# Reordering of the pipelined step across the DMA queue, TensorE, ScalarE and VectorE: stack loads, q-part stores, routing logits and output turns

A Trainium2 kernel in raw Bass, reviewed for correctness before it was run.

## The reference

~~~python
import numpy as np
import jax
import jax.numpy as jnp
def _softmax(x, axis=-1):
    return jax.nn.softmax(x, axis=axis)
def _gelu(x):
    return jax.nn.gelu(x, approximate=True)
def _silu(x):
    return jax.nn.silu(x)
def _sigmoid(x):
    return jax.nn.sigmoid(x)
def _layernorm(x, axis=-1, eps=1e-05):
    m = jnp.mean(x, axis=axis, keepdims=True)
    v = jnp.var(x, axis=axis, keepdims=True)
    return (x - m) / jnp.sqrt(v + eps)
def _scatter_add(tgt, idx, src, axis=0):
    return tgt.at[idx].add(src)
def _segment_sum(src, seg, n):
    return jax.ops.segment_sum(src, seg, n)
kernel_name = 'mk_xattn_ffn_d1_seqx_r4_3fc444'
def setup_inputs(seed: int=0):
    np.random.seed(seed)
    _w = jnp.asarray
    def _rec_inputs():
        import jax
        import jax.numpy as jnp
        _rk = jax.random.key(seed)
        x = -1.394e-06 + 0.9999 * jax.random.normal(jax.random.fold_in(_rk, 1), (128, 128, 256), jnp.float32)
        _lenS = 128 - jax.random.randint(jax.random.fold_in(_rk, 7), (128,), 0, max(1, 128 // 4) + 1, jnp.int32)
        _lenS2 = 128 - jax.random.randint(jax.random.fold_in(_rk, 8), (128,), 0, max(1, 128 // 4) + 1, jnp.int32)
        _ctx_1024P = jax.random.normal(jax.random.fold_in(_rk, 11), (128, 16, 256), jnp.float32)
        _ctx_1024c = jax.random.dirichlet(jax.random.fold_in(_rk, 511), 0.3 * jnp.ones((16,), jnp.float32), (128, 128))
        _ctx_1024t = jnp.einsum('bsk,bkd->bsd', _ctx_1024c, _ctx_1024P)
        _ctx_1024t = _ctx_1024t * jax.lax.rsqrt(jnp.mean(jnp.square(_ctx_1024t)) + 1e-12) * 0.953939
        ctx_1024 = -0.000292821 + 1.00034 * (_ctx_1024t + 0.3 * jax.random.normal(jax.random.fold_in(_rk, 611), (128, 128, 256), jnp.float32))
        return (x, ctx_1024)
    x, ctx_1024 = _rec_inputs()
    def _L0_xattn_setup():
        import jax, jax.numpy as jnp
        import numpy as np
        B, N, T = (2, 512, 512)
        ENC, DEC, HID = (256, 256, 256)
        HEADS = 16
        DH = HID // HEADS
        HALF = DH // 2
        LAMBDA_INIT = 0.8
        key = jax.random.key(seed)
        ks = jax.random.split(key, 9)
        s = 0.02
        return {'encoder_feature': jax.random.normal(ks[0], (B, N, ENC), jnp.float32), 'decoder_feature': jax.random.normal(ks[1], (B, T, DEC), jnp.float32), 'Wq': jax.random.normal(ks[2], (HID, DEC), jnp.float32) * s, 'Wk': jax.random.normal(ks[3], (HID, ENC), jnp.float32) * s, 'Wv': jax.random.normal(ks[4], (HID, ENC), jnp.float32) * s, 'lambda_q1': jax.random.normal(ks[5], (HALF,), jnp.float32) * 0.1, 'lambda_q2': jax.random.normal(ks[6], (HALF,), jnp.float32) * 0.1, 'lambda_k1': jax.random.normal(ks[7], (HALF,), jnp.float32) * 0.1, 'lambda_k2': jax.random.normal(ks[8], (HALF,), jnp.float32) * 0.1}
    _L0_xattn_all = _L0_xattn_setup()
    _L0_xattn_in = {k: v for k, v in _L0_xattn_all.items() if k in ('Wq', 'Wk', 'Wv', 'lambda_q1', 'lambda_q2', 'lambda_k1', 'lambda_k2')}
    del _L0_xattn_all
    def _L0_ffn_setup():
        import jax, jax.numpy as jnp
        import numpy as np
        H = 256
        M = 128
        E = 16
        TOP_K = 2
        SCALE = 2.5
        NORM_TOPK = True
        B, S = (1, 256)
        def _moe(x, gate_w, w_gate, w_up, w_down, ws_gate, ws_up, ws_down):
            T = x.shape[0]
            shared = jax.nn.silu(x @ ws_gate) * (x @ ws_up) @ ws_down
            scores = jax.nn.sigmoid(x.astype(jnp.float32) @ gate_w.T.astype(jnp.float32))
            topk_w, topk_idx = jax.lax.top_k(scores, TOP_K)
            if NORM_TOPK and TOP_K > 1:
                topk_w = topk_w / (topk_w.sum(-1, keepdims=True) + 1e-20)
            topk_w = topk_w * SCALE
            route = jnp.zeros((T, E), topk_w.dtype).at[jnp.arange(T)[:, None], topk_idx].set(topk_w)
            g = jnp.einsum('th,ehm->etm', x, w_gate)
            u = jnp.einsum('th,ehm->etm', x, w_up)
            eo = jnp.einsum('etm,emh->eth', jax.nn.silu(g) * u, w_down)
            routed = jnp.einsum('te,eth->th', route.astype(x.dtype), eo)
            return routed + shared
        key = jax.random.key(seed)
        ks = jax.random.split(key, 8)
        std = 0.02
        return {'hidden_states': jax.random.normal(ks[0], (B, S, H), jnp.float32), 'gate_w': jax.random.normal(ks[1], (E, H), jnp.float32) * std, 'w_gate': jax.random.normal(ks[2], (E, H, M), jnp.float32) * std, 'w_up': jax.random.normal(ks[3], (E, H, M), jnp.float32) * std, 'w_down': jax.random.normal(ks[4], (E, M, H), jnp.float32) * std, 'ws_gate': jax.random.normal(ks[5], (H, M), jnp.float32) * std, 'ws_up': jax.random.normal(ks[6], (H, M), jnp.float32) * std, 'ws_down': jax.random.normal(ks[7], (M, H), jnp.float32) * std}
    _L0_ffn_all = _L0_ffn_setup()
    _L0_ffn_in = {k: v for k, v in _L0_ffn_all.items() if k in ('gate_w', 'w_gate', 'w_up', 'w_down', 'ws_gate', 'ws_up', 'ws_down')}
    del _L0_ffn_all
    return {'x': x, 'ctx_1024': ctx_1024, 'L0_xattn_Wq': _L0_xattn_in['Wq'], 'L0_xattn_Wk': _L0_xattn_in['Wk'], 'L0_xattn_Wv': _L0_xattn_in['Wv'], 'L0_xattn_lambda_q1': _L0_xattn_in['lambda_q1'], 'L0_xattn_lambda_q2': _L0_xattn_in['lambda_q2'], 'L0_xattn_lambda_k1': _L0_xattn_in['lambda_k1'], 'L0_xattn_lambda_k2': _L0_xattn_in['lambda_k2'], 'L0_ffn_gate_w': _L0_ffn_in['gate_w'], 'L0_ffn_w_gate': _L0_ffn_in['w_gate'], 'L0_ffn_w_up': _L0_ffn_in['w_up'], 'L0_ffn_w_down': _L0_ffn_in['w_down'], 'L0_ffn_ws_gate': _L0_ffn_in['ws_gate'], 'L0_ffn_ws_up': _L0_ffn_in['ws_up'], 'L0_ffn_ws_down': _L0_ffn_in['ws_down']}
def reference(x, ctx_1024, L0_xattn_Wq, L0_xattn_Wk, L0_xattn_Wv, L0_xattn_lambda_q1, L0_xattn_lambda_q2, L0_xattn_lambda_k1, L0_xattn_lambda_k2, L0_ffn_gate_w, L0_ffn_w_gate, L0_ffn_w_up, L0_ffn_w_down, L0_ffn_ws_gate, L0_ffn_ws_up, L0_ffn_ws_down):
    import jax
    import jax.numpy as jnp
    def _L0_xattn_ref(encoder_feature, decoder_feature, Wq, Wk, Wv, lambda_q1, lambda_q2, lambda_k1, lambda_k2):
        import jax, jax.numpy as jnp
        import numpy as np
        B, N, T = (2, 512, 512)
        ENC, DEC, HID = (256, 256, 256)
        HEADS = 16
        DH = HID // HEADS
        HALF = DH // 2
        LAMBDA_INIT = 0.8
        b, n, _ = encoder_feature.shape
        _, t, _ = decoder_feature.shape
        hid = Wq.shape[0]
        dh = hid // HEADS
        half = dh // 2
        q = decoder_feature @ Wq.T
        k = encoder_feature @ Wk.T
        v = encoder_feature @ Wv.T
        q = q.reshape(b, t, 2 * HEADS, half).transpose(0, 2, 1, 3)
        k = k.reshape(b, n, 2 * HEADS, half).transpose(0, 2, 1, 3)
        v = v.reshape(b, n, HEADS, dh).transpose(0, 2, 1, 3)
        lam = jnp.exp(jnp.sum(lambda_q1 * lambda_k1)) - jnp.exp(jnp.sum(lambda_q2 * lambda_k2)) + LAMBDA_INIT
        scale = 1.0 / jnp.sqrt(jnp.float32(half))
        att = jax.nn.softmax(jnp.einsum('bhtd,bhnd->bhtn', q, k) * scale, axis=-1)
        att = att.reshape(b, HEADS, 2, t, n)
        att = att[:, :, 0] - lam * att[:, :, 1]
        out = jnp.einsum('bhtn,bhnd->bhtd', att, v)
        return out.transpose(0, 2, 1, 3).reshape(b, t, hid)
    def _L0_ffn_ref(hidden_states, gate_w, w_gate, w_up, w_down, ws_gate, ws_up, ws_down):
        import jax, jax.numpy as jnp
        import numpy as np
        H = 256
        M = 128
        E = 16
        TOP_K = 2
        SCALE = 2.5
        NORM_TOPK = True
        B, S = (1, 256)
        def _moe(x, gate_w, w_gate, w_up, w_down, ws_gate, ws_up, ws_down):
            T = x.shape[0]
            shared = jax.nn.silu(x @ ws_gate) * (x @ ws_up) @ ws_down
            scores = jax.nn.sigmoid(x.astype(jnp.float32) @ gate_w.T.astype(jnp.float32))
            topk_w, topk_idx = jax.lax.top_k(scores, TOP_K)
            if NORM_TOPK and TOP_K > 1:
                topk_w = topk_w / (topk_w.sum(-1, keepdims=True) + 1e-20)
            topk_w = topk_w * SCALE
            route = jnp.zeros((T, E), topk_w.dtype).at[jnp.arange(T)[:, None], topk_idx].set(topk_w)
            g = jnp.einsum('th,ehm->etm', x, w_gate)
            u = jnp.einsum('th,ehm->etm', x, w_up)
            eo = jnp.einsum('etm,emh->eth', jax.nn.silu(g) * u, w_down)
            routed = jnp.einsum('te,eth->th', route.astype(x.dtype), eo)
            return routed + shared
        b, s, h = hidden_states.shape
        x = hidden_states.reshape(-1, h)
        out = _moe(x, gate_w, w_gate, w_up, w_down, ws_gate, ws_up, ws_down)
        return out.reshape(b, s, h)
    x = x + _L0_xattn_ref(ctx_1024, _layernorm(x, axis=-1), L0_xattn_Wq, L0_xattn_Wk, L0_xattn_Wv, L0_xattn_lambda_q1, L0_xattn_lambda_q2, L0_xattn_lambda_k1, L0_xattn_lambda_k2)
    x = x + _L0_ffn_ref(_layernorm(x, axis=-1), L0_ffn_gate_w, L0_ffn_w_gate, L0_ffn_w_up, L0_ffn_w_down, L0_ffn_ws_gate, L0_ffn_ws_up, L0_ffn_ws_down)
    return x
_drawn_inputs = setup_inputs
def setup_inputs(seed=0):
    import zlib
    import numpy as np
    out = dict(_drawn_inputs(seed))
    spreads = {}
    factors = {'L0_xattn_Wq': 6.906,
     'L0_xattn_Wk': 6.917,
     'L0_xattn_lambda_q1': 8.0,
     'L0_xattn_lambda_q2': 8.0,
     'L0_xattn_lambda_k1': 8.0,
     'L0_xattn_lambda_k2': 6.544,
     'L0_ffn_gate_w': 2.865,
     'L0_ffn_w_gate': 2.703,
     'L0_ffn_w_up': 2.671,
     'L0_ffn_w_down': 2.67,
     'L0_ffn_ws_gate': 4.845,
     'L0_ffn_ws_up': 4.754,
     'L0_ffn_ws_down': 4.774}
    for name, (base, spread) in spreads.items():
        noise = np.random.default_rng([zlib.crc32(name.encode()), seed]).standard_normal(out[name].shape)
        drawn = base * np.exp(spread * noise) if base else spread * noise
        out[name] = jnp.asarray(drawn.astype(out[name].dtype))
    for name, factor in factors.items():
        out[name] = (out[name] * factor).astype(out[name].dtype)
    return out
~~~

## The kernel before

This version passed the check below.

Parts that the change does not touch are left out, as marked.

~~~python
from contextlib import ExitStack
import concourse.bass as bass
from concourse import mybir
ALU = mybir.AluOpType
ACT = mybir.ActivationFunctionType
AX = mybir.AxisListType
F32 = mybir.dt.float32
BF16 = mybir.dt.bfloat16
F32R = mybir.dt.float32r
U32 = mybir.dt.uint32
I32 = mybir.dt.int32
P = 128
HEADS = 16
SUB = 2 * HEADS
PARTS = 3
ROWS = 48
KROWS = ROWS + 2
CHUNK = 4
NCH = 2 * SUB // CHUNK
SLOT = 32
LAMBDA_INIT = 0.8
EPS = 1e-5
ROUTE_SCALE = 2.5
TOPK = 2
COMBINE_AT = (8, 13)
TURN_AT = (7, 12, 15)
class Step:
    def __init__(self, k, off, unroll=2):
        self.k, self.off, self.unroll = k, off, unroll
    def plus(self, n):
        return Step(self.k, self.off + n, self.unroll)
    def idx(self):
# ... lines 33 to 39 left out
def program(nc, x, ctxT, lq1, lk1, lq2, lk2, wqT, wkT, wvT, gate_wT, w_gu, w_dn, ws_gu, ws_dn, out):
    NB, _, D = x.shape
    NS = NB // 2
    T = NB * P
    E = gate_wT.shape[-1]
    NT = T // P + E
    E2 = TOPK * E
    REG = T + 2 * P
    N_FIRST = E // 2 * REG
    N_SECOND = (NT + E) * P
    DK = D // P
    SHH = SUB // 2
    DH = D // HEADS
    HALF = DH // 2
    SW = 2 * P
    HID = w_dn.shape[0]
    VW = 2 * HEADS * SLOT
    RW = 2 * D + 8
    C_POS, C_E, C_W, C_TOK = 2 * D, 2 * D + 2, 2 * D + 4, 2 * D + 6
    NOWHERE = 1 << 22
    RING = 16
# ... lines 61 to 63 left out
    stack_dram = nc.dram_tensor("stack_dram", (2, 2, 2 * PARTS, 2, 2, HALF, SHH, P), BF16, kind="Internal").ap()
    base_dram = nc.dram_tensor("base_dram", (N_FIRST, D), F32, kind="Internal").ap()
    rows_dram = nc.dram_tensor("rows_dram", (N_FIRST, RW - D), F32, kind="Internal").ap()
    rows2_dram = nc.dram_tensor("rows2_dram", (N_SECOND, RW), F32, kind="Internal").ap()
    out_rows = out.rearrange("b p d -> (b p) d")
    with ExitStack() as st:
        def sb(name, shape, dt=F32):
            return st.enter_context(nc.sbuf_tensor(name, shape, dt))
        def ps(name):
            return st.enter_context(nc.psum_tensor(name, [P, 512], F32))
        def sem(name):
            return st.enter_context(nc.semaphore(name))
# ... lines 76 to 220 left out
        SETUP = 34
        N_W = 10
        N_SPLIT = 3
        Q_RUNS, K_RUNS = ((0, 0, 3), (3, 0, 2), (5, 0, 1)), ((0, 0, 2), (2, 0, 2), (4, 0, 1), (5, 2, 1))
        PW_Q, PW_K = len(Q_RUNS) * 16, len(K_RUNS) * 16
        STK = 2 * 16
        MR = 2 * 16
        SCAT = 4 * 16
        ROW = (2 * 16, 16)
        BEFORE = (0, 2 * 16 * NT // RING)
        TAB_COUNT, TAB_TILES, TAB_PAST = 3, 7, 22
        RT = 10
# ... lines 233 to 264 left out
        NT_HI = 16 + (NT - 23) // 16 * 16
# ... lines 266 to 284 left out
        def _(sp):
# ... lines 286 to 289 left out
            sp.dma_start(gw_sb[:, :, :], gate_wT).then_inc(d_w, 16)
            sp.dma_start(ws_gu_sb[:, :, :], ws_gu).then_inc(d_w, 16)
            sp.dma_start(ws_dn_sb[:, :], ws_dn).then_inc(d_w, 16)
            for n, src in enumerate((lq1, lq2, lk1, lk2)):
                sp.dma_start(lam_in[:, n, :], src.partition_broadcast(P)).then_inc(d_w, 16)
            def put_parts(s, n, part, landed):
                for u in range(2):
                    for h in range(2):
                        wait(sp, d_stk[u][h], STK, s, -STK)
                for r, first, m in (Q_RUNS, K_RUNS)[n]:
                    sp.dma_start(stack_dram[s.par(), n, r:r + m].rearrange("r h u d j t -> (d j) (r h u) t"),
                                 part[:, first:first + m, :].rearrange("p r (v t) -> p (r v) t", t=P)).then_inc(landed, 16)
            def load_stacks(s, u, h):
                p = s.par()
                for n, buf in ((0, q_st[p]), (1, k_st[p])):
                    sp.dma_start(buf[64 * h:64 * h + ROWS, u, :, :].rearrange("p j t -> p (j t)"),
                                 stack_dram[p, n, :, h, u].rearrange("r d j t -> r d (j t)")).then_inc(d_stk[u][h], 16)
            def put_max(s, u):
                wait(sp, a_mT, 2, s, u + 1)
                for h in range(2):
                    row = 64 * h + ROWS
                    sp.dma_start(q_st[s.par()][row:row + 2, u, :, :],
                                 mxT[u][2 * SHH * h:2 * SHH * (h + 1), :]).then_inc(d_m[u], 16)
            def step(it):
                a, b, n2, xs = it.plus(3), it.plus(1), it.plus(2), it.plus(4)
                p = it.par()
                if it.is_in(0, NS):
                    put_max(it, 1)
                if b.is_in(0, NS):
                    wait(sp, p_st, NCH, it)
                    load_stacks(b, 1, 1)
                    load_stacks(b, 1, 0)
                if n2.is_in(0, NS):
                    wait(sp, g_ks, 1, n2, 1)
                    put_parts(n2, 1, kp, d_kw)
                if xs.is_in(1, NS):
                    wait(sp, g_cl, 1, xs)
                    sp.dma_start(c_in[:, :, :],
                                 ctxT[bass.ds(xs.idx(), 1)].rearrange("g p k t -> (g p) k t")).then_inc(d_c, 16)
                if n2.is_in(0, NS):
                    wait(sp, p_st, NCH, it, NCH // 2)
                    wait(sp, d_qw, PW_Q, n2, PW_Q)
                    wait(sp, d_kw, PW_K, n2, PW_K)
                    if n2.k is None and n2.off < 2:
                        sp.wait_ge(g_ones, n2.off + 1)
                    load_stacks(n2, 0, 1)
                if b.is_in(0, NS):
                    put_max(b, 0)
                if n2.is_in(0, NS):
                    load_stacks(n2, 0, 0)
                if b.is_in(0, NS):
                    wait(sp, g_x2, 4, it, 0)
                    sp.dma_start(x_res[1 - p][:, :, :],
                                 x_g[bass.ds(b.idx(), 1)].rearrange("g p u d -> (g p) u d")).then_inc(d_res[1 - p], 16)
                if xs.plus(1).is_in(1, NS):
                    wait(sp, a_n1, 2, xs, 2)
                    sp.dma_start(x_in[:, :, :],
                                 x_g[bass.ds(xs.plus(1).idx(), 1)].rearrange("g p u d -> (g p) u d")).then_inc(d_x, 16)
                if a.is_in(0, NS):
                    wait(sp, g_qs, 1, a, 1)
                    put_parts(a, 0, qp, d_qw)
                if it.k is None and 0 <= it.off < lo:
                    e = slice(it.off * E // lo, (it.off + 1) * E // lo)
                    sp.dma_start(w_gu_sb[:, e], w_gu[:, e]).then_inc(d_we, 16)
                    sp.dma_start(w_dn_sb[:, e, :], w_dn[:, e]).then_inc(d_we, 16)
            steps(sp, step)
            pad_rows(sp, 0)
            sp.wait_ge(d_pad, 16 * 3 * E)
            for i in range(2):
                sp.wait_ge(d_scat[i], SCAT * (NS // 2))
            sp.wait_ge(v_row, 2)
            sp.wait_ge(p_st, NCH * NS)
            sp.wait_ge(p_mx, NCH * NS)
            def tile(ph, j):
                t = j.plus(8)
                if t.is_in(0, NT):
                    wait_par(sp, d_eo, 16, t.plus(ph * NT - RING))
                    r = load(sp, row_tab[0:1, bass.ds(t.plus(ph * NT).idx(), 1)], (N_FIRST, N_SECOND)[ph] - P)
                    row, landed = tok[t.off % RING], d_row[t.off % RING]
                    if ph == 0:
                        sp.dma_start(row[:, D:RW], rows_dram[bass.ds(r, P), :]).then_inc(landed, 16)
                        sp.dma_start(row[:, 0:D], base_dram[bass.ds(r, P), :]).then_inc(landed, 16)
                    else:
                        sp.dma_start(row[:, :], rows2_dram[bass.ds(r, P), :]).then_inc(landed, 16)
            for ph in range(TOPK):
# ... lines 375 to 378 left out
        def _(pe):
            pe.wait_ge(d_w, 16 * N_W)
            pe.wait_ge(g_set, SETUP)
            pe.wait_ge(v_wl, N_SPLIT)
            M0, M1 = ms_ps
            OT, TO = o_ps
            def scores(s, k, i):
                u, c = divmod(k, NCH // 2)
                h, p, j = c // 4, s.par(), CHUNK * (c % 4) + i
                return pe.matmul(st_ps[k % 2][:, i * P:(i + 1) * P], k_st[p][64 * h:64 * h + KROWS, u, j, :],
                                 q_st[p][64 * h:64 * h + KROWS, u, j, :], start=True, stop=True)
            def maxima(s, k, i):
                u, c = divmod(k ^ 4, NCH // 2)
                h, p, j = c // 4, s.par(), CHUNK * (c % 4) + i
                return pe.matmul(mx_ps[k % 2][:, i * P:(i + 1) * P], q_st[p][64 * h:64 * h + ROWS, u, j, :],
                                 k_st[p][64 * h:64 * h + ROWS, u, j, :], start=True, stop=True)
            def both(it, b, k, do_c, do_b):
                u = k // (NCH // 2)
                if do_b:
                    if k % 4 == 0:
                        wait(pe, d_stk[u][1 - k // 4 % 2], STK, b, STK)
                    wait(pe, v_red, NCH, b, k - 1)
                if do_c and k % (NCH // 2) == 0:
                    wait(pe, d_m[u], MR, it, MR)
                for i in range(CHUNK):
                    if do_b:
                        mm = maxima(b, k, i)
                        if i == CHUNK - 1:
                            mm.then_inc(p_mx, 1)
                    if do_c:
                        mm = scores(it, k, i)
                        if i == CHUNK - 1:
                            mm.then_inc(p_st, 1)
            def attend(s, k):
                for kk in (k, k + 1):
                    u, c = divmod(kk, NCH // 2)
                    if kk == 0:
                        wait(pe, a_v, 1, s, 1)
# ... lines 417 to 450 left out
            def value(s, u):
                for h in range(DK):
                    mm = product(M0[:, u * SW:(u + 1) * SW], [c[s.par()][:, h, u * P:(u + 1) * P] for c in (c_hi, c_lo)],
                                 [w[:, 2, h, :] for w in (w_hi, w_lo)], h == 0, h == DK - 1)
                return mm
            def gate_up(k):
# ... lines 457 to 459 left out
                return mm
            def logits():
                for u in range(2):
                    for h in range(DK):
                        mm = pe.matmul(M0[:, u * E:(u + 1) * E], h2T[:, h, u * P:(u + 1) * P], gw_sb[:, h, :],
                                       start=(h == 0), stop=(h == DK - 1))
                return mm
            def clear(it, bank, n):
                a, b, d, r = it.plus(3), it.plus(1), it.plus(-1), it.plus(-2)
                users = {"M0": (((a_v, 1, b, 1),), ((a_e, 1, r, 1),), ((a_dn, 1, r, 1),), ((a_k, 2, a, 2),)),
                         "M1": (((v_x, 1, a, 1),), ((v_sh, 1, r, 1),), ((v_q, 1, a, 1),), ((a_h, 1, d, 1),)),
                         "TO": (((a_mT, 2, it, 2),), ((v_cb, 4, d, 4),), ((v_cb, 4, it, 1),), ((v_pf, 1, r, 1),),
# ... lines 472 to 475 left out
                            wait(pe, sem, inc, s, j if i < n else j - inc, last=NS)
            def side(it, k):
                a, b, d, r = it.plus(3), it.plus(1), it.plus(-1), it.plus(-2)
                do_a, do_b, do_c, do_d, do_r = (s.is_in(0, NS) for s in (a, b, it, d, r))
                if k == 0 and do_a:
                    clear(it, "M1", 0)
                    wait(pe, a_n1, 2, a, 2)
                    turn(xn, M1, p_xT)
                if k == 1 and do_c:
                    clear(it, "TO", 0)
                    turn_max(it, 1)
                if k in (1, 2) and do_b:
                    if k == 1:
                        clear(it, "M0", 0)
                    mm = value(b, k - 1)
                    if k == 2:
                        mm.then_inc(p_v, 1)
                if k in (3, 5) and do_r:
                    if k == 3:
                        clear(it, "M1", 1)
                        wait(pe, a_h, 1, r, 1)
                    mm = gate_up(k // 2 - 1)
                    if k == 5:
                        mm.then_inc(p_su, 1)
                if k == 3 and do_d:
                    clear(it, "TO", 1)
                    turn_out(d, 3)
                if k == 4 and do_r:
                    clear(it, "M0", 1)
                    logits().then_inc(p_lg, 1)
                if k in TURN_AT and do_c:
                    h = TURN_AT.index(k)
                    clear(it, "TO", (2, 5, 6)[h])
                    turn_out(it, h)
                if k in (8, 9) and do_r:
                    if k == 8:
                        clear(it, "M0", 2)
                        wait(pe, v_sh, 1, r, 1)
                    u = k - 8
                    mm = pe.matmul(M0[:, u * D:(u + 1) * D], sh_h[:, u * P:(u + 1) * P], ws_dn_sb[:, :], start=True, stop=True)
                    if k == 9:
                        mm.then_inc(p_sd, 1)
                if k in (9, 10) and do_a:
                    if k == 9:
                        clear(it, "M1", 2)
                        wait(pe, v_x, 1, a, 1)
                    mm = project(0, (x_hi, x_lo), M1, k - 9)
                    if k == 10:
                        mm.then_inc(p_q, 1)
                if k == 9 and do_r:
                    clear(it, "TO", 3)
                    wait(pe, v_hot, 1, r, 1)
                    flat = hot[:, :, :, :].rearrange("p u k e -> p (u k e)")
                    pe.matmul(TO[:, 0:2 * E2], upper[:, :], flat, start=True, stop=True)
                    pe.matmul(TO[:, 2 * E2:4 * E2], onesb[:, :], flat, start=True, stop=True).then_inc(p_pf, 1)
                if k == 11 and do_b:
                    clear(it, "TO", 4)
                    turn_max(b, 0)
                if k in (11, 14) and do_a:
                    if k == 11:
                        clear(it, "M0", 3)
                        wait(pe, g_cl, 1, a, 1)
                    mm = project(1, (c_hi[a.par()], c_lo[a.par()]), M0, (k - 11) // 3)
                    if k == 14:
                        mm.then_inc(p_k, 1)
                if k == 13 and do_d:
                    clear(it, "M1", 3)
                    wait(pe, a_n2, 2, d, 2)
                    for u in range(2):
# ... lines 545 to 548 left out
            def step(it):
                b, d = it.plus(1), it.plus(-1)
                for k in range(NCH):
                    cur, prev = it.is_in(0, NS), k < 2 and d.is_in(0, NS)
                    if cur or prev or k >= 2:
                        if it.is_in(0, NS + (1 if k < 2 else 0)):
                            wait(pe, a_exp, NCH, it, k - 1)
                    both(it, b, k, cur, b.is_in(0, NS))
                    if k == 1 and prev:
                        attend(d, NCH - 2)
                    elif k % 2 and k > 1 and cur:
                        attend(it, k - 3)
# ... lines 561 to 565 left out
            pe.wait_ge(a_v, NS)
            pe.wait_ge(a_e, NS)
            pe.wait_ge(a_dn, NS)
            pe.wait_ge(a_k, 2 * NS)
            for n, row in enumerate((tiles_f, turn_r, far_r)):
                mm = pe.transpose(M0[0:E2, n * P:(n + 1) * P], row[:, :], ident[:, :])
            mm.then_inc(p_tab, 1)
            pe.wait_ge(v_tab, TAB_TILES + 1)
            pe.matmul(M1[0:E2, 0:1], upto[:, :], tiles_n, start=True, stop=True).then_inc(p_tab, 1)
            pe.wait_ge(v_tab, TAB_PAST)
            for k in range(TOPK):
                pe.matmul(M0[0:1, k * NT:(k + 1) * NT], of_k[:, k:k + 1], past[:, :], start=True, stop=True)
            pe.matmul(M1[0:1, 0:NT], turns, past[:, :], start=True, stop=True)
            pe.matmul(M1[0:1, NT:2 * NT], jump[:, :], past[:, :], start=True, stop=True).then_inc(p_tab, 1)
            pe.wait_ge(a_exp, NCH * NS)
            pe.wait_ge(v_red, NCH * NS)
            pe.wait_ge(v_cb, 4 * NS)
            pe.wait_ge(a_o, 4 * NS)
# ... lines 584 to 590 left out
            def tile(ph, j):
# ... lines 592 to 613 left out
                if t.is_in(0, NT):
                    wait(pe, v_hid[ph], 1, t, 1)
                    wait(pe, a_hT[ph], 1, t, -1)
                    pe.transpose(hp_ps[t.off % 2][:, 0:P], hid[t.off % 4][:, :], ident[:, :]).then_inc(p_hp[ph], 1)
                t = j.plus(-2)
                if t.is_in(0, NT):
                    wait(pe, a_hT[ph], 1, t, 1)
# ... lines 621 to 630 left out
        def _(act):
            M0, M1 = ms_ps
            TO = o_ps[1]
            act.wait_ge(d_w, 16 * N_W)
            act.wait_ge(v_lam, 2)
            nc.scalar.activation(lam_e[:, :], lam_s[:, :], ACT.Exp).then_inc(a_lam, 1)
            for weights, high, _ in split_w:
                nc.scalar.activation(rnd(high), weights, ACT.Copy).then_inc(a_wh, 1)
            act.wait_ge(v_lam, 6)
            def copy_max(s, u):
                wait(act, p_mT, 2, s, u + 1)
                wait(act, d_m[u], MR, s)
                nc.scalar.activation(mxT[u][:, :], TO.bitcast(BF16)[0:2 * SUB, 0:P], ACT.Copy).then_inc(a_mT, 1)
            def norm(s, src, mv, nb, dst, g_nb, a_done):
                wait(act, g_nb, 2, s, 2)
                for u in range(2):
                    nc.scalar.activation(dst[:, u, :], src[:, u, :], ACT.Identity, bias=nb[:, u:u + 1],
                                         scale=mv[:, u, 1:2]).then_inc(a_done, 1)
            def copy_out(s, h):
                wait(act, p_pv, NCH, s, 4 * (h + 1))
                wait(act, p_o, 4, s, h - 1)
                halves = [(oT[h % 2][:, :, i * P:(i + 1) * P], o_ps[0][:, :].rearrange("p (g i n) -> p g i n", g=2, i=2)[:, :, i])
                          for i in range(2)]
                nc.scalar.activation(*halves[0], ACT.Copy)
                nc.scalar.activation(*halves[1], ACT.Identity, scale=lam_col[:, 0:1]).then_inc(a_o, 1)
            def step(it):
                a, b, k2, d, xs, r = it.plus(3), it.plus(1), it.plus(2), it.plus(-1), it.plus(4), it.plus(-2)
                do_a, do_b, do_k, do_c, do_d, do_xs, do_r = (s.is_in(0, NS) for s in (a, b, k2, it, d, xs, r))
                for k in range(NCH):
                    if do_c:
                        wait(act, p_st, NCH, it, k + 1)
                        wait(act, p_pv, NCH, it, k - 3)
                        nc.scalar.activation(prob[k % 4][:, :], st_ps[k % 2][:, :], ACT.Exp,
                                             scale=float(HALF) ** -0.5).then_inc(a_exp, 1)
                    if k == 0 and do_a:
                        wait(act, p_xT, 1, a, 1)
                        wait(act, p_q, 1, a)
                        nc.scalar.activation(rnd(x_hi[:, :, :]), M1[:, :], ACT.Copy).then_inc(a_x, 1)
                    if k == 1 and do_d:
                        copy_out(d, 3)
                    if k == 1 and do_c:
                        copy_max(it, 1)
                    if k == 3 and do_b:
                        wait(act, p_v, 1, b, 1)
                        wait(act, p_pv, NCH, it)
                        nc.scalar.activation(v_sb[b.par()][:, :].rearrange("p (u h d) -> p u h d", u=2,
                                                                              h=HEADS)[:, :, :, 0:DH],
                                             M0[:, :].rearrange("p (u h d) -> p u h d", u=2, h=HEADS),
                                             ACT.Copy).then_inc(a_v, 1)
                    if k == 4 and do_k:
                        wait(act, g_kr, 1, k2, 1)
                        nc.scalar.activation(kp[:, 1, :], k_rest[:, :], ACT.Copy).then_inc(a_kb, 1)
                    if k == 5 and do_r:
                        wait(act, p_lg, 1, r, 1)
                        wait(act, v_rt, RT, r)
                        nc.scalar.activation(ez[:, :, 0], M0[:, 0:2 * E], ACT.Exp, scale=-1.0).then_inc(a_e, 1)
                    if k == 6 and do_r:
                        wait(act, p_su, 1, r, 1)
                        wait(act, v_sg, 1, r)
                        nc.scalar.activation(sh_t[:, :], M1[:, 0:SW], ACT.Tanh, scale=0.5).then_inc(a_sh, 1)
                    if k in (5, 9, 13) and do_c:
                        copy_out(it, k // 4 - 1)
                    if k == 6 and do_a:
                        wait(act, d_c, 16, a, 16)
                        wait(act, p_v, 1, b, 1)
                        nc.scalar.activation(rnd(c_hi[a.par()][:, :, :]), c_in[:, :, :], ACT.Copy).then_inc(a_ch, 1)
                    if k == 7 and do_xs:
                        wait(act, d_x, 16, xs, 16)
                        wait(act, p_xT, 1, xs)
                        norm(xs, x_in, mv1, nb1, xn, g_nb1, a_n1)
                    if k == 10 and do_r:
                        wait(act, p_sd, 1, r, 1)
                        wait(act, g_base, 1, r)
                        nc.scalar.activation(sh_o[:, :, :], M0[:, :], ACT.Copy).then_inc(a_dn, 1)
                    if k == 11 and do_a:
                        wait(act, p_q, 1, a, 1)
                        wait(act, d_qw, PW_Q, a)
                        nc.scalar.activation(qp[:, 0, :], M1[:, :], ACT.Copy).then_inc(a_q, 1)
                    if k == 12 and do_b:
                        copy_max(b, 0)
                    if k == 12 and do_d:
                        wait(act, p_hT, 1, d)
                        wait_par(act, d_scat, SCAT, d.plus(-2))
                        norm(d, x2[d.par()], mv2, nb2, rowt[d.par()][:, :, D:2 * D], g_nb2, a_n2)
                    if k == 13 and do_a:
                        wait(act, v_q, 1, a, 1)
                        nc.scalar.activation(qp[:, 1, :], q_rest[:, :], ACT.Copy).then_inc(a_qb, 1)
                    if k == 14 and do_d:
                        wait(act, p_hT, 1, d, 1)
                        wait(act, p_lg, 1, d)
                        wait(act, p_su, 1, d)
                        nc.scalar.activation(h2T[:, :, :], M1[:, :], ACT.Copy).then_inc(a_h, 1)
                    if k == 15 and do_a:
                        wait(act, p_k, 1, a, 1)
                        wait(act, d_kw, PW_K, a)
                        wait(act, g_kr, 1, a)
                        nc.scalar.activation(kp[:, 0, :], M0[:, :], ACT.Copy).then_inc(a_k, 1)
                        nc.scalar.activation(k_all[:, :], M0[:, :], ACT.Copy).then_inc(a_k, 1)
            steps(act, step)
            pad_rows(act, 1)
            def tile(ph, j):
                t = j.plus(4)
                if t.is_in(0, NT):
                    wait(act, p_tp[ph], 1, t, 1)
                    wait(act, p_gu[ph], 1, t, -3)
                    nc.scalar.activation(rows_T[t.off % 4][:, :], tp_ps[t.off % 2][:, 0:D], ACT.Copy).then_inc(a_tp[ph], 1)
                t = j.plus(2)
                if t.is_in(0, NT):
                    wait(act, p_gu[ph], 1, t, 1)
# ... lines 740 to 752 left out
        def _(dve):
            v = nc.vector
            M0, M1 = ms_ps
            TO = o_ps[1]
            for i in range(2):
# ... lines 758 to 786 left out
            def reduce_max(s, k):
                u, c = divmod(k ^ 4, NCH // 2)
                wait(dve, p_mx, NCH, s, k + 1)
                if k % (NCH // 2) == 0:
                    wait(dve, (g_mx, v_mx)[u], 1, s)
# ... lines 792 to 794 left out
                if k == NCH - 1:
                    wait(dve, v_red, NCH, s, k + 1)
                    wait(dve, p_mT, 2, s)
                    v.tensor_copy(mxp[:, u, :, 0, :], mx[:, u, :].rearrange("p (h j) -> p h j", h=2)).then_inc(v_mxa, 1)
# ... lines 799 to 810 left out
            def stats(s, src, st_b, mv, v_b, v_s, g_done):
# ... lines 812 to 814 left out
                for u in range(2):
                    wait(dve, v_b, 2, s, u + 1, plain=True)
                    v.bn_aggr(mv[:, u, :], st_b[:, u, :]).then_inc(v_s, 1)
            def shared_hidden(s):
                wait(dve, a_sh, 1, s, 1)
                v.scalar_tensor_tensor(sh_g[:, :], sh_t[:, :], 1.0, M1[:, 0:SW], ALU.add, ALU.mult).then_inc(v_sg, 1)
# ... lines 821 to 823 left out
            def best_two(s):
                wait(dve, a_e, 1, s, 1)
                v.tensor_reduce(ez1[:, :], ez[:, :, :], AX.X, ALU.add).then_inc(v_rt, 1)
                wait(dve, v_rt, RT, s, 1)
                v.reciprocal(score[:, :, :], ez1[:, :].rearrange("p (u e) -> p u e", u=2)).then_inc(v_rt, 1)
                wait(dve, v_rt, RT, s, 2, plain=True)
                for u in range(2):
                    v.max(top[:, u, :], score[:, u, :]).then_inc(v_rt, 1)
                wait(dve, v_rt, RT, s, 4, plain=True)
                for u in range(2):
                    v.max_index(topi[:, u, :], top[:, u, :], score[:, u, :]).then_inc(v_rt, 1)
            def choice(s):
                row = rowt[s.par()]
                wait(dve, v_rt, RT, s, 6)
                v.tensor_copy(row[:, :, C_E:C_E + TOPK], topi[:, :, 0:TOPK]).then_inc(v_rt, 1)
                wait(dve, v_rt, RT, s, 7)
                v.tensor_tensor(hot[:, :, :, :], iota_e[:, :].unsqueeze(1).unsqueeze(1).to_broadcast([P, 2, TOPK, E]),
                                row[:, :, C_E:C_E + TOPK].unsqueeze(3).to_broadcast([P, 2, TOPK, E]),
                                ALU.is_equal).then_inc(v_hot, 1)
            def places(s):
# ... lines 844 to 847 left out
                wait(dve, p_pf, 1, s, 1)
                v.tensor_reduce(both, top[:, :, 0:TOPK], AX.X, ALU.add).then_inc(v_rt, 1)
                v.tensor_tensor(base[:, 1, :], base[:, 0, :], tot[:, 0, :], ALU.add).then_inc(v_ps, 1)
                wait(dve, v_rt, RT, s, 8)
                v.tensor_scalar(safe, both, 1e-20, None, ALU.add).then_inc(v_rt, 1)
                wait(dve, v_ps, 3, s, 1)
                v.tensor_tensor(place.rearrange("p (u e) -> p u e", u=2), place.rearrange("p (u e) -> p u e", u=2),
                                base[:, :, :], ALU.add).then_inc(v_ps, 1)
                wait(dve, v_rt, RT, s, 9)
                v.reciprocal(part, safe).then_inc(v_rt, 1)
                wait(dve, v_ps, 3, s, 2)
                v.tensor_tensor(base[:, 0, :], base[:, 1, :], tot[:, 1, :], ALU.add).then_inc(v_bs, 1)
                v.tensor_tensor(hotp[:, :, :, :].rearrange("p u k e -> p (u k e)"),
                                hot[:, :, :, :].rearrange("p u k e -> p (u k e)"), place, ALU.mult).then_inc(v_ps, 1)
                wait(dve, v_rt, RT, s, 10)
                v.scalar_tensor_tensor(row[:, :, C_W:C_W + TOPK], top[:, :, 0:TOPK], ROUTE_SCALE,
                                       part.unsqueeze(2).to_broadcast([P, 2, TOPK]), ALU.mult,
                                       ALU.mult).then_inc(v_pf, 1)
            def positions(s):
                row = rowt[s.par()]
                wait(dve, v_ps, 3, s, 3)
                v.tensor_reduce(row[:, :, C_POS:C_POS + TOPK], hotp[:, :, :, :], AX.X, ALU.add).then_inc(v_w, 1)
                wait(dve, v_w, 1, s, 1)
                wait_par(dve, d_scat, SCAT, s.plus(-2))
                v.scalar_tensor_tensor(posi[s.par()][:, :], row[:, :, C_POS], -1.0, row[:, :, C_POS], ALU.mult,
                                       ALU.max).then_inc(v_pos, 1)
            def step(it):
                a, b, d, xs, r = it.plus(3), it.plus(1), it.plus(-1), it.plus(4), it.plus(-2)
                do_a, do_b, do_c, do_d, do_xs, do_r = (s.is_in(0, NS) for s in (a, b, it, d, xs, r))
                for k in range(NCH):
                    if do_b:
                        reduce_max(b, k)
                    if k == 0 and do_d:
                        combine(d, 2)
                    if k == 0 and do_a:
                        low(a, M1, a_x, x_hi, x_lo, v_x)
                    if k == 2 and do_xs:
                        wait(dve, d_x, 16, xs, 16)
                        stats(xs, x_in, bs1, mv1, v_b1, v_s1, a_n1)
                    if k == 4 and do_d:
                        combine(d, 3)
                    if k == 6 and do_r:
                        best_two(r)
                    if k == 7 and do_r:
                        shared_hidden(r)
                        choice(r)
                    if k in COMBINE_AT and do_c:
                        combine(it, COMBINE_AT.index(k))
                    if k == 9 and do_d:
                        wait(dve, g_x2, 4, d, 4)
                        stats(d, x2[d.par()], bs2, mv2, v_b2, v_s2, a_n2)
                    if k == 10 and do_r:
                        places(r)
                    if k == 11 and do_r:
                        positions(r)
                    if k == 12 and do_a:
                        rest(a, M1, a_q, qp, q_rest, g_qs, v_q)
            steps(dve, step)
            n_tab = [0]
            def tab(ins):
                ins.then_inc(v_tab, 1)
                n_tab[0] += 1
                dve.wait_ge(v_tab, n_tab[0])
            dve.wait_ge(v_bs, NS)
            dve.wait_ge(g_set, SETUP)
            tab(v.tensor_tensor(base[:, 1, :], base[:, 0, :], sign[:, :], ALU.mult))
            tab(v.tensor_tensor(count[:, :], base[:, 1, :], first_pos[:, :], ALU.subtract))
            tab(v.tensor_tensor(count[:, :], count[:, :], sign[:, :], ALU.mult))
            assert n_tab[0] == TAB_COUNT
            tab(v.tensor_scalar(tiles_f[:, :], count[:, :], float(P - 1), None, ALU.add))
            tab(v.tensor_copy(tiles_i[:, :], tiles_f[:, :]))
            tab(v.tensor_scalar(tiles_s[:, :], tiles_i[:, :], 7, None, ALU.logical_shift_right))
            tab(v.tensor_copy(tiles_f[:, :], tiles_s[:, :]))
            assert n_tab[0] == TAB_TILES
            dve.wait_ge(p_tab, 1)
            tab(v.tensor_copy(stood[:, :], M0[0:E2, 0:3 * P].rearrange("e (n p) -> e n p", n=3)[:, :, 0]))
            whole = tiles_f[:, E:E2]
            for i, src in enumerate((whole, sums[0][:, :], sums[1][:, :], sums[2][:, :])):
# ... lines 926 to 944 left out
            dve.wait_ge(p_tab, 3)
            v.tensor_scalar(expert_tab[:, :], M0[0:1, 0:TOPK * NT], float(E - 1), None, ALU.min).then_inc(v_row, 1)
            tab(v.tensor_scalar(over[:, :], M0[0:1, 0:TOPK * NT], float(E), None, ALU.is_ge))
            v.scalar_tensor_tensor(row_f[:, NT:2 * NT], M0[0:1, NT:2 * NT], float(P), tile_row[:, :], ALU.mult, ALU.add)
            tab(v.scalar_tensor_tensor(row_g[:, 0:NT], M1[0:1, 0:NT], 1.0, tile_row[:, :], ALU.add, ALU.mult))
            tab(v.tensor_tensor(row_f[:, 0:NT], row_g[:, 0:NT], M1[0:1, NT:2 * NT], ALU.add))
# ... lines 951 to 955 left out
            def tile(ph, j):
                t = j.plus(3)
                if ph == 0 and t.is_in(0, NT):
                    row, n = tok[t.off % RING], t.off % 2
# ... lines 960 to 985 left out
        def _(gp):
# ... lines 987 to 1043 left out
            def first_maxima(s):
                wait(gp, v_red, NCH, s, NCH // 2)
                wait(gp, p_mT, 2, s, -1)
                g.tensor_copy(mxp[:, 0, :, 0, :], mx[:, 0, :].rearrange("p (h j) -> p h j", h=2)).then_inc(g_mxa, 1)
# ... lines 1048 to 1064 left out
            def residual(s, h):
# ... lines 1066 to 1073 left out
                if h == 0:
                    wait_par(gp, d_res, 16, s)
                    wait(gp, g_base, 1, s.plus(-1))
                    wait(gp, a_n2, 2, s.plus(-1))
                g.tensor_tensor(x2[p][:, u, m * P:(m + 1) * P].rearrange("p (h d) -> p h d", d=DH), att[:, :, :],
                                x_res[p][:, u, m * P:(m + 1) * P].rearrange("p (h d) -> p h d", d=DH),
# ... lines 1080 to 1147 left out
def kernel(x, ctx_1024, L0_xattn_Wq, L0_xattn_Wk, L0_xattn_Wv, L0_xattn_lambda_q1, L0_xattn_lambda_q2,
# ... lines 1149 to 1176 left out
    for name, a in laid.items():
        a = np.ascontiguousarray(a)
        arrays["in_" + name] = a
        args[name] = nc.dram_tensor("in_" + name, a.shape, mybir.dt.from_np(a.dtype), kind="ExternalInput").ap()
    out = nc.dram_tensor("out", x.shape, F32, kind="ExternalOutput").ap()
# ... lines 1182 to 1185 left out
~~~

## The change

The change shortens stalls in the software-pipelined attention and routing step. The SP queue stores the q parts at the start of the following step, no longer at the end of the current one, and issues two stack loads before the maxima-row writes they used to follow. Routing logits and their exponential run one slot earlier, and the last output turn and its combine run one slot later. VectorE does the shared hidden product before the top-two selection, and the transposed maxima are copied out at slot 11.

~~~diff
--- before.py
+++ after.py
@@ -310,17 +310,20 @@
                     row = 64 * h + ROWS
                     sp.dma_start(q_st[s.par()][row:row + 2, u, :, :],
                                  mxT[u][2 * SHH * h:2 * SHH * (h + 1), :]).then_inc(d_m[u], 16)
             def step(it):
-                a, b, n2, xs = it.plus(3), it.plus(1), it.plus(2), it.plus(4)
+                b, n2, xs = it.plus(1), it.plus(2), it.plus(4)
                 p = it.par()
+                if b.is_in(0, NS):
+                    wait(sp, p_st, NCH, it)
+                    load_stacks(b, 1, 1)
                 if it.is_in(0, NS):
                     put_max(it, 1)
                 if b.is_in(0, NS):
-                    wait(sp, p_st, NCH, it)
-                    load_stacks(b, 1, 1)
                     load_stacks(b, 1, 0)
                 if n2.is_in(0, NS):
+                    wait(sp, g_qs, 1, n2, 1)
+                    put_parts(n2, 0, qp, d_qw)
                     wait(sp, g_ks, 1, n2, 1)
                     put_parts(n2, 1, kp, d_kw)
                 if xs.is_in(1, NS):
                     wait(sp, g_cl, 1, xs)
@@ -332,23 +335,19 @@
                     wait(sp, d_kw, PW_K, n2, PW_K)
                     if n2.k is None and n2.off < 2:
                         sp.wait_ge(g_ones, n2.off + 1)
                     load_stacks(n2, 0, 1)
+                    load_stacks(n2, 0, 0)
                 if b.is_in(0, NS):
                     put_max(b, 0)
-                if n2.is_in(0, NS):
-                    load_stacks(n2, 0, 0)
                 if b.is_in(0, NS):
                     wait(sp, g_x2, 4, it, 0)
                     sp.dma_start(x_res[1 - p][:, :, :],
                                  x_g[bass.ds(b.idx(), 1)].rearrange("g p u d -> (g p) u d")).then_inc(d_res[1 - p], 16)
                 if xs.plus(1).is_in(1, NS):
                     wait(sp, a_n1, 2, xs, 2)
                     sp.dma_start(x_in[:, :, :],
                                  x_g[bass.ds(xs.plus(1).idx(), 1)].rearrange("g p u d -> (g p) u d")).then_inc(d_x, 16)
-                if a.is_in(0, NS):
-                    wait(sp, g_qs, 1, a, 1)
-                    put_parts(a, 0, qp, d_qw)
                 if it.k is None and 0 <= it.off < lo:
                     e = slice(it.off * E // lo, (it.off + 1) * E // lo)
                     sp.dma_start(w_gu_sb[:, e], w_gu[:, e]).then_inc(d_we, 16)
                     sp.dma_start(w_dn_sb[:, e, :], w_dn[:, e]).then_inc(d_we, 16)
@@ -496,14 +495,14 @@
                         wait(pe, a_h, 1, r, 1)
                     mm = gate_up(k // 2 - 1)
                     if k == 5:
                         mm.then_inc(p_su, 1)
-                if k == 3 and do_d:
+                if k == 3 and do_r:
+                    clear(it, "M0", 1)
+                    logits().then_inc(p_lg, 1)
+                if k == 4 and do_d:
                     clear(it, "TO", 1)
                     turn_out(d, 3)
-                if k == 4 and do_r:
-                    clear(it, "M0", 1)
-                    logits().then_inc(p_lg, 1)
                 if k in TURN_AT and do_c:
                     h = TURN_AT.index(k)
                     clear(it, "TO", (2, 5, 6)[h])
                     turn_out(it, h)
@@ -676,20 +675,22 @@
                         nc.scalar.activation(v_sb[b.par()][:, :].rearrange("p (u h d) -> p u h d", u=2,
                                                                               h=HEADS)[:, :, :, 0:DH],
                                              M0[:, :].rearrange("p (u h d) -> p u h d", u=2, h=HEADS),
                                              ACT.Copy).then_inc(a_v, 1)
+                    if k == 4 and do_r:
+                        wait(act, p_lg, 1, r, 1)
+                        wait(act, v_rt, RT, r)
+                        nc.scalar.activation(ez[:, :, 0], M0[:, 0:2 * E], ACT.Exp, scale=-1.0).then_inc(a_e, 1)
                     if k == 4 and do_k:
                         wait(act, g_kr, 1, k2, 1)
                         nc.scalar.activation(kp[:, 1, :], k_rest[:, :], ACT.Copy).then_inc(a_kb, 1)
-                    if k == 5 and do_r:
-                        wait(act, p_lg, 1, r, 1)
-                        wait(act, v_rt, RT, r)
-                        nc.scalar.activation(ez[:, :, 0], M0[:, 0:2 * E], ACT.Exp, scale=-1.0).then_inc(a_e, 1)
+                    if k == 5 and do_c:
+                        copy_out(it, 0)
                     if k == 6 and do_r:
                         wait(act, p_su, 1, r, 1)
                         wait(act, v_sg, 1, r)
                         nc.scalar.activation(sh_t[:, :], M1[:, 0:SW], ACT.Tanh, scale=0.5).then_inc(a_sh, 1)
-                    if k in (5, 9, 13) and do_c:
+                    if k in (9, 13) and do_c:
                         copy_out(it, k // 4 - 1)
                     if k == 6 and do_a:
                         wait(act, d_c, 16, a, 16)
                         wait(act, p_v, 1, b, 1)
@@ -701,14 +702,14 @@
                     if k == 10 and do_r:
                         wait(act, p_sd, 1, r, 1)
                         wait(act, g_base, 1, r)
                         nc.scalar.activation(sh_o[:, :, :], M0[:, :], ACT.Copy).then_inc(a_dn, 1)
+                    if k == 11 and do_b:
+                        copy_max(b, 0)
                     if k == 11 and do_a:
                         wait(act, p_q, 1, a, 1)
                         wait(act, d_qw, PW_Q, a)
                         nc.scalar.activation(qp[:, 0, :], M1[:, :], ACT.Copy).then_inc(a_q, 1)
-                    if k == 12 and do_b:
-                        copy_max(b, 0)
                     if k == 12 and do_d:
                         wait(act, p_hT, 1, d)
                         wait_par(act, d_scat, SCAT, d.plus(-2))
                         norm(d, x2[d.par()], mv2, nb2, rowt[d.par()][:, :, D:2 * D], g_nb2, a_n2)
@@ -883,17 +884,18 @@
                         low(a, M1, a_x, x_hi, x_lo, v_x)
                     if k == 2 and do_xs:
                         wait(dve, d_x, 16, xs, 16)
                         stats(xs, x_in, bs1, mv1, v_b1, v_s1, a_n1)
-                    if k == 4 and do_d:
+                    if k == 5 and do_d:
                         combine(d, 3)
                     if k == 6 and do_r:
+                        shared_hidden(r)
+                    if k == 7 and do_r:
                         best_two(r)
-                    if k == 7 and do_r:
-                        shared_hidden(r)
-                        choice(r)
                     if k in COMBINE_AT and do_c:
                         combine(it, COMBINE_AT.index(k))
+                    if k == 8 and do_r:
+                        choice(r)
                     if k == 9 and do_d:
                         wait(dve, g_x2, 4, d, 4)
                         stats(d, x2[d.par()], bs2, mv2, v_b2, v_s2, a_n2)
                     if k == 10 and do_r:
~~~

## The check

The check is the build for the chip, then a run in the instruction-level simulator with its race detector on. The run must end, and the outputs must be finite and agree with the reference within bounds. The ways it can end:

A. it passes
B. a data race: two accesses to the same memory (SBUF, PSUM or DRAM) that nothing orders, a PSUM bank conflict among them
C. a semaphore race: a wait that different increments can meet, or an increment or clear that is not ordered with a wait and can change what the wait sees
D. deadlock or hang: instructions wait on each other for ever, whether the build finds the cycle, the simulator stops, or the run times out
E. NaN or inf turns up in an output or on the way
F. wrong values: finite, but they differ from the reference by more than the check allows
G. a read of memory that was never written or still holds another tile's data, or an access out of bounds
H. the build refuses the kernel: no space, an operand or instruction that the hardware rules do not allow, or a check of the builder such as low-precision accumulation
I. the chip stops the program with an error

## The review, before the run

**SP, q parts.** `put_parts(n2, 0, ...)` now runs in step it.
- ACT overwrites `qp` at k=11 after `d_qw >= 48*(it+3)`. SP reaches that store after needing only `a_mT >= 2*it+2` (ACT k=1) and the previous step's `g_qs`, so there is no cycle.
- The `stack_dram` overwrite waits for `d_stk >= 32*(it+1)`, which means loads 0..it. PE waited on those in step it-1, and `p_st >= 16*it` shows it.
- `load_stacks(n2, ...)` still follows the `d_qw` and `d_kw` waits. No use of `a` remains in the SP step.

**Stack buffers, data.** `load_stacks(b,1,*)` overwrites what scores(it-1, k=8..15) read, covered by `p_st >= 16*it`. `load_stacks(n2,0,*)` overwrites what scores(it, k=0..7) read, covered by `p_st >= 16*it+8`. `put_max` rows are disjoint from both. `g_ones` still precedes the first load of each parity.

**d_stk counts.** Each load adds 32 from two DMAs, and both parities share one semaphore. A later load must therefore not be issued until PE has passed its wait for the earlier one, or SP has waited for the earlier one's full count. In steady state the `p_st` waits ensure this. In the prologue `p_st` is trivial, so other edges must do it:
- `load(1,0,1)`, step -1: PE waits at k=0. `g_ks >= 2` follows ACT k=4, which follows `p_v` (PE k=2). Ordered.
- `load(1,1,1)`, step 0, now ahead of `put_max(0,1)`: PE waits at k=8. `put_max(0,0)` in step -1 needed `a_mT >= 1`, from PE's turn at k=11. Ordered.
- `load(1,1,0)`: PE waits at k=12. It still follows `put_max(0,1)`. Ordered.
- `load(1,0,0)`, step -1: PE waits for `d_stk[0][0] >= 32` at k=4. Before, this load followed `put_max(b, 0)`, whose `a_mT >= 1` proved PE past k=4. Now it precedes it.

The SP waits left before `load(1,0,0)` are:
- `g_qs >= 2`, which comes from step -2.
- `g_ks >= 2`, which proves PE past only k=2.
- `g_cl >= 3`, after ACT k=6. That needs only `p_v`, since there is no exp at it=-1.
- `p_st >= -8`, which is void.
- the q/k part landings, and `g_ones`.

`put_parts(1, ...)` waits for `d_stk >= 0`, which is void too. So PE's 32 could be met by one DMA of load 0 and one of load 1. The Trainium skill's DMA page says completions are not FIFO per issuing engine and warns of two in-flight DMAs sharing a semaphore.

One thing could still close this: GpSimd running `first_maxima(0)` (`v_red >= 8`) before the c_lo work behind `g_cl`. That order is in code not shown. By producer slot (ACT k=6 against DVE k=7), c_lo more likely comes first.

**TensorE.** Logits at k=3 clear M0 against `a_v` (ACT k=3). That needs PE scores k=3, `p_v` and `p_pv >= 16*it`, all issued earlier. h2T is guarded by `wait(pe, a_h, 1, r, 1)` in the same slot, earlier in program order. The TO users still run in table order: 1, 4, 7, 9, 11, 12, 15.

**ScalarE.** `ez` at k=4 waits for `p_lg` (PE k=3) and `v_rt >= 10r`. `copy_max(b,0)` at k=11 waits for PE's turn in the same slot, which needs `v_pf` from DVE k=10 and nothing from ACT past k=10 in the code shown. PE's next TO use at k=12 comes after it.

**VectorE.** `combine(d,3)` at k=5 needs PE k=4, and `turn_out(it,0)` at k=7 waits for it. `shared_hidden` at k=6 needs ACT k=6, and PE uses `sh_h` at k=8. `choice` at k=8 feeds PE k=9. The ten `v_rt` increments keep their order and thresholds.

Shapes, dtypes and arithmetic are untouched, so wrong values or NaN would have to come from lost ordering.

**Least trusted:** `load_stacks(n2, 0, 0)` ahead of `put_max(b, 0)` at it=-1.

A 0.42, B 0.05, C 0.44, D 0.05, E 0.005, F 0.01, G 0.015, H 0.005, I 0.005.

Forecast: C.

## The result

The version failed with a semaphore race.

~~~text
SemaphoreRace: SP (I-110) increments semaphore 113:d_stk00 from 32 to 48 and is not ordered after PE (I-2281)'s wait for it >= 32, which can be met by SP (I-86) (incremented it to 16), SP (I-87) (incremented it to 32) and also by SP (I-87) (incremented it to 32) and this update: on hardware the wait may pass after either.
~~~

## The repair

A later version passed the same check. Against the failing version:

~~~diff
--- before.py
+++ after.py
@@ -325,18 +325,19 @@
                     put_parts(n2, 0, qp, d_qw)
                     wait(sp, g_ks, 1, n2, 1)
                     put_parts(n2, 1, kp, d_kw)
                 if xs.is_in(1, NS):
                     wait(sp, g_cl, 1, xs)
                     sp.dma_start(c_in[:, :, :],
                                  ctxT[bass.ds(xs.idx(), 1)].rearrange("g p k t -> (g p) k t")).then_inc(d_c, 16)
                 if n2.is_in(0, NS):
                     wait(sp, p_st, NCH, it, NCH // 2)
+                    wait(sp, p_mx, NCH, b, NCH // 2)
                     wait(sp, d_qw, PW_Q, n2, PW_Q)
                     wait(sp, d_kw, PW_K, n2, PW_K)
                     if n2.k is None and n2.off < 2:
                         sp.wait_ge(g_ones, n2.off + 1)
                     load_stacks(n2, 0, 1)
                     load_stacks(n2, 0, 0)
                 if b.is_in(0, NS):
                     put_max(b, 0)
                 if b.is_in(0, NS):
~~~

## Why

**The fault.** The failing version moves `load_stacks(n2, 0, 0)` ahead of `put_max(b, 0)`. `put_max` waits for `a_mT`, and in trip it=-1 that wait was what kept the load behind TensorE.

**Counts on `d_stk[0][0]`.** `load_stacks` issues two DMAs, each with `.then_inc(d_stk[u][h], 16)`.
- Trip it=-2 has n2=0. Load 0 takes the semaphore 0 → 16 → 32, which are I-86 and I-87 in the message.
- Trip it=-1 has n2=1. The first DMA of load 1 takes it 32 → 48, which is I-110.

**The wait.** TensorE executes `wait(pe, d_stk[u][1 - k // 4 % 2], STK, b, STK)` when `k % 4 == 0`. Index [0][0] comes up only at k=4, and b=0 in trip it=-1 gives the threshold 32. The helper `wait` is not printed; the reading sem >= inc·s + n agrees with the message. Load 1 need not come after that wait. The wait can then be met by I-86 and I-87, or by I-87 and I-110 while I-86 is still in flight.

**Why the old order was safe.** In trip it=-1, `put_max(b, 0)` needs `a_mT` >= 1. That increment comes from `copy_max(b, 0)`, which waits on `p_mT`. TensorE's `turn_max(b, 0)` stands at k=11, after the k=4 wait. Load 1 was issued after all of this.

**Why the remaining waits do not help at it=-1.**
- `wait(sp, p_st, NCH, it, NCH // 2)` asks for 16·(-1)+8 = -8, which is already true.
- `g_qs` >= 2 counts group 1, whose q parts ScalarE copies in trip -2.
- The `d_qw` and `d_kw` waits count SP's own stores.
- `g_ks` and `g_cl` appear to reach back to ScalarE slots that need `p_v`, which TensorE raises at k=2, before k=4. The GpSimd code behind both is not printed, but the tool found no ordering through it.

In later trips `p_st` >= 16·it+8 comes from scores at k=7 of the same step, after the k=4 wait. The hole is therefore in the prologue alone.

**The repair.** Its only new line is `wait(sp, p_mx, NCH, b, NCH // 2)`. With b=0 it asks for `p_mx` >= 8. TensorE raises `p_mx` once per k, on the last `maxima` matmul, so the eighth increment comes at k=7, in program order after the k=4 wait. Both DMAs of load 1 now follow TensorE's wait, and the two pairings of increments reduce to one.

This cures the fault: it adds a real ordering edge. In steady trips it adds nothing, since each chunk's last `maxima` matmul is issued just before its last `scores` matmul, and SP already waits for that one through `p_st`. At it=-2, b=-1 and the threshold is -8, also void, and there is no earlier load to protect.

**What has nothing to do with it.** The repair leaves every other line of the change in place and the check passes. With the new wait in place, the check finds no fault in the earlier `load_stacks(b, 1, 1)`, the moved `put_parts(n2, 0, qp, d_qw)`, the shifted `logits()` and `turn_out(d, 3)`, and the ScalarE and VectorE slot changes.

**Not settled.** The tool names one update only. The second DMA of load 1 stands behind the same missing edge, but no message shows it. Moving `load_stacks(n2, 0, 0)` back behind `put_max(b, 0)`, with the rest of the change kept, should also work; not run.

## On a chip

Results on a chip could be harmed: TensorE could pass its wait with one of load 0's transfers still in flight, and `maxima` would then read bytes of `q_st` or `k_st` that have not landed. This rests on the Trainium skill's DMA page, which says that completions are not first-in-first-out per issuing engine and reports stale reads when two DMAs in flight share a semaphore. Load 0 is issued a whole step earlier, so the window is probably rare; no run on a chip is shown.

## The review in hindsight

The review chose the right letter and the right place. The step that decided it was to list what each semaphore threshold becomes in the prologue. There it found `p_st >= -8` void, and saw that `load(1,0,0)` had lost the `a_mT >= 1` that "proved PE past k=4".

It checked each of the four `d_stk` semaphores separately, which cleared the moved `load(1,1,1)` and the unmoved `load(1,0,1)` and `load(1,1,0)`. Its sentence "PE's 32 could be met by one DMA of load 0 and one of load 1" is the pairing that the tool printed.

It gave a pass almost the same chance, because the GpSimd order behind `g_cl` was in lines left out. That doubt was fair, and the run resolved it towards the race.

## What to carry to other kernels

When an issue is moved ahead of a neighbour that waits, ask what that wait was also ordering, including semaphores that the neighbour does not name. For a semaphore that successive DMA batches share, check that something orders each batch after the consumer's wait for the one before, or after that earlier batch's full count has arrived. Work the thresholds out for the prologue trips as well: a wait such as `p_st` >= 16·it+8 that covers every steady trip is void at it=-1. Choose a replacement edge that still counts there, as `p_mx` with b does here.
